# A change to a kernel

A Trainium2 kernel in Tile for eight cores. Each change is traced through the code before it is run; then its result is given, and at the end why.

## The inputs

From the reference program:

~~~python
kernel_name = 'mk_sandwich_d1_jaxref_r8_185eba'
~~~

The reference program's inputs, by name, type and shape, before any split over the cores:

~~~text
L0_attn_x: bfloat16 [8, 512, 128]
L0_attn_ln1_w: bfloat16 [128]
L0_attn_Wq: bfloat16 [128, 128]
L0_attn_Wk: bfloat16 [128, 128]
L0_attn_Wv: bfloat16 [128, 128]
L0_attn_rel_bias: bfloat16 [32, 16]
L0_attn_scale: bfloat16 [16]
L0_attn_Wo: bfloat16 [128, 128]
L0_attn_ln2_w: bfloat16 [128]
L0_attn_W1: bfloat16 [128, 512]
L0_attn_W2: bfloat16 [512, 128]
L0_ffn_router_w: bfloat16 [8, 128]
L0_ffn_gate_w: bfloat16 [8, 352, 128]
L0_ffn_up_w: bfloat16 [8, 352, 128]
L0_ffn_down_w: bfloat16 [8, 128, 352]
~~~

## The kernel

This version passes the check below.

~~~python
import math
from contextlib import ExitStack
import ml_dtypes
import numpy as np
from concourse import bass, mybir
from concourse.libnrt import (
    PhysicalAddress,
    get_dma_mask_from_physical,
    logical_to_physical_core_id,
)
BF = mybir.dt.bfloat16
F32 = mybir.dt.float32
AF = mybir.ActivationFunctionType
ALU = mybir.AluOpType
AX = mybir.AxisListType
ET = mybir.EngineType
CORES = ("core_a", "core_b", "hbm")
NSYNC = mybir.DependencyInfo(mybir.DependencyClass.NoSync, mybir.DependencyReason.DATA)
def input_shard_spec():
    return {
        "L0_attn_x": (CORES, None, None),
        "L0_ffn_gate_w": (CORES, None, None),
        "L0_ffn_up_w": (CORES, None, None),
        "L0_ffn_down_w": (CORES, None, None),
    }
def _bucket(d):
    if d < 16:
        return d
    return min(16 + int(np.float32(np.log(np.float32(d) / np.float32(16))) / np.float32(math.log(8.0)) * np.float32(16)), 31)
C_ID, C_BLK, C_SEL0, C_MASK = 0, 128, 256, 384
C_END = 388
def _consts():
    a = np.zeros((128, C_END), np.float32)
    p = np.arange(128)
    a[p, C_ID + p] = 1.0
    a[:, C_BLK:C_BLK + 128] = (p[:, None] // 8 == p[None, :] // 8)
    for c in range(4):
        a[:, C_MASK + c] = (p // 8) % 4 == c
    a[:, C_SEL0] = 1.0
    b = np.zeros((32, 256), np.float32)
    for i in range(256):
        b[_bucket(i + 1), i] += 1.0
        b[31, i] -= 1.0
    return [v.astype(ml_dtypes.bfloat16) for v in (a, b)]
def kernel(tc, ins, outs):
    nc = tc.nc
    x = ins["L0_attn_x"]
    out = outs[0]
    ca, cb = _consts()
    ca_d = nc.inline_tensor(ca, name="ca_d")
    cb_d = nc.inline_tensor(cb, name="cb_d")
    def raw(i):
        return i.ins if hasattr(i, "ins") else i
    def dep(frm, to):
        tc.add_manual_dep(raw(frm), raw(to).name, NSYNC, reason="order")
    es = ExitStack()
    with es:
        cp = es.enter_context(tc.sbuf_pool(name="cp", bufs=1))
        wk = es.enter_context(tc.sbuf_pool(name="wk", bufs=2))
        pp = es.enter_context(tc.sbuf_pool(name="pp", bufs=8))
        dr = es.enter_context(tc.tile_pool(name="dr", bufs=1, space=bass.MemoryType.DRAM))
        es2 = ExitStack()
        ps_m = es2.enter_context(tc.psum_pool(name="ps_m", bufs=3))
        ps_s = es2.enter_context(tc.psum_pool(name="ps_s", bufs=2))
        ps_y = es2.enter_context(tc.psum_pool(name="ps_y", bufs=1))
        misc = [ps_m]
        def mtile(shape, dt=F32):
            return misc[0].tile(shape, dt, name="mm", tag="m")
        mine = cp.tile([128, 1152], BF, name="mine")
        every = cp.tile([128, 8, 1152], BF, name="every")
        gb = [cp.tile([128, 8, 256], BF, name=f"gb{h}") for h in range(2)]
        tcc = es.enter_context(tc.collective(replica_groups=[list(range(8))], shared_outs=[every[:], gb[0][:], gb[1][:]], sems=3))
        nc.scalar.preload_act_table_set("natural_log_exp_and_others")
        xs = cp.tile([128, 4, 128], BF, name="xs")
        nc.sync.dma_start(out=xs[:].rearrange("p (h t) d -> p h (t d)", h=2), in_=x[0, :, :].rearrange("(h p t) d -> p h (t d)", h=2, t=2))
        sc32 = cp.tile([32, 16], BF, name="sc32")
        nc.scalar.dma_start(out=sc32[:], in_=ins["L0_attn_scale"][:].partition_broadcast(32))
        relb = cp.tile([32, 16], BF, name="relb")
        nc.scalar.dma_start(out=relb[:], in_=ins["L0_attn_rel_bias"][:, :])
        cst = cp.tile([128, C_END], BF, name="cst")
        nc.sync.dma_start(out=cst[:], in_=ca_d[:, :])
        oh = cp.tile([32, 256], BF, name="oh")
        nc.sync.dma_start(out=oh[:], in_=cb_d[:, :])
        wqkv = cp.tile([128, 3, 128], BF, name="wqkv")
        ln1 = cp.tile([128, 1], BF, name="ln1")
        sch = cp.tile([128, 1], BF, name="sch")
        nc.gpsimd.dma_start(out=ln1[:], in_=ins["L0_attn_ln1_w"][:].unsqueeze(1))
        nc.gpsimd.dma_start(out=wqkv[:, 0, :], in_=ins["L0_attn_Wq"][:, :])
        nc.gpsimd.dma_start(out=wqkv[:, 1, :], in_=ins["L0_attn_Wk"][:, :])
        nc.gpsimd.dma_start(out=sch[:], in_=ins["L0_attn_scale"][:].unsqueeze(1).broadcast_to([16, 8]))
        nc.gpsimd.dma_start(out=wqkv[:, 2, :], in_=ins["L0_attn_Wv"][:, :])
        ga = cp.tile([128, 3, 128], BF, name="ga")
        ua = cp.tile([128, 3, 128], BF, name="ua")
        da = cp.tile([128, 352], BF, name="da")
        wo = cp.tile([128, 128], BF, name="wo")
        w1 = cp.tile([128, 512], BF, name="w1")
        w2 = cp.tile([128, 4, 128], BF, name="w2")
        ln2 = cp.tile([128, 1], BF, name="ln2")
        rw = cp.tile([8, 128], BF, name="rw")
        fm = cp.tile([128, 8], F32, name="fm")
        eps6 = cp.tile([128, 1], F32, name="eps6")
        halfm = cp.tile([128, 2], F32, name="halfm")
        vx = cp.tile([128, 4, 16, 9], BF, name="vx")
        fsb = cp.tile([16, 384], BF, name="fsb")
        fdr = dr.tile([16, 384], BF, name="fdr")
        ee = cp.tile([128, 16, 384], BF, name="ee")
        rbs = cp.tile([32, 16], F32, name="rbs")
        rbh = cp.tile([32, 2, 16], BF, name="rbh")
        st = cp.tile([128, 4, 6], F32, name="st")
        mv = cp.tile([128, 4, 2], F32, name="mv")
        vv = cp.tile([128, 2, 4], F32, name="vv")
        rab = cp.tile([128, 2, 4], F32, name="rab")
        xn = cp.tile([128, 4, 128], BF, name="xn")
        xl = cp.tile([128, 4, 128], F32, name="xl")
        xlb = cp.tile([128, 4, 128], BF, name="xlb")
        xnT = cp.tile([128, 512], BF, name="xnT")
        xr = cp.tile([128, 512], BF, name="xr")
        qn = cp.tile([128, 512], BF, name="qn")
        kn = cp.tile([128, 512], BF, name="kn")
        ktm = cp.tile([128, 4, 512], BF, name="ktm")
        ident = cst[:, C_ID:C_ID + 128]
        blk1 = cst[:, C_BLK:C_BLK + 128]
        perm = lambda a: a.rearrange("b (j c) -> b c j", c=4)
        fap = fdr[:]
        def rev(kb, n):
            a = xnT[:]
            return bass.AP(a.tensor, a.offset + kb * 128 + 127, [list(a.ap[0]), [128, n], [-1, 128]])
        def bns(hf):
            for t in range(2):
                nc.vector.bn_stats(out=st[:, hf * 2 + t, :], in_=xs[:, hf * 2 + t, :])
        def stats(hf):
            bns(hf)
            stats2(hf)
        def stats2(hf):
            for t in range(2):
                nc.vector.bn_aggr(out=mv[:, hf * 2 + t, :], in_=st[:, hf * 2 + t, :])
            h2 = slice(hf * 2, hf * 2 + 2)
            nc.vector.tensor_scalar(out=vv[:, 0, h2], in0=mv[:, h2, 1], scalar1=1.0 + 1e-6, scalar2=1e-11, op0=ALU.mult, op1=ALU.add)
            nc.vector.tensor_scalar(out=vv[:, 1, h2], in0=mv[:, h2, 1], scalar1=1e-5, scalar2=None, op0=ALU.add)
            nc.scalar.activation(out=vv[:, :, h2], in_=vv[:, :, h2], func=AF.Ln)
            nc.scalar.activation(out=rab[:, :, h2], in_=vv[:, :, h2], func=AF.Exp, scale=-0.5)
        def normx(hf):
            for t in range(2):
                b = hf * 2 + t
                nc.vector.tensor_scalar(out=xn[:, b, :], in0=xs[:, b, :], scalar1=mv[:, b, 0:1], scalar2=rab[:, 0, b:b + 1], op0=ALU.subtract, op1=ALU.mult)
            xnp = mtile([128, 2, 128], BF)
            for t in range(2):
                nc.tensor.transpose(out=xnp[:, t, :], in_=xn[:, hf * 2 + t, :], identity=ident)
            return xnp
        def evacx(hf, xnp):
            hs = slice(hf * 256, hf * 256 + 256)
            nc.vector.tensor_scalar(out=xnT[:, hs].rearrange("p (q t) -> p t q", t=2), in0=xnp[:], scalar1=fm[:, 4:5], scalar2=None, op0=ALU.mult)
        def proj(hf):
            hs = slice(hf * 256, hf * 256 + 256)
            qk = ps_s.tile([128, 2, 512], F32, name="ss", tag="s")
            nc.tensor.matmul(out=qk[:, 0, 0:256], lhsT=wqkv[:, 0, :], rhs=xnT[:, hs], start=True, stop=True)
            nc.tensor.matmul(out=qk[:, 0, 256:512], lhsT=wqkv[:, 1, :], rhs=rev(hf * 2, 2), start=True, stop=True)
            sq = wk.tile([128, 512], BF, name="sq")
            nc.scalar.activation(out=sq[:], in_=qk[:, 0, :], func=AF.Square)
            nc.tensor.matmul(out=qk[:, 1, :], lhsT=blk1, rhs=sq[:], start=True, stop=True)
            rr = wk.tile([128, 512], F32, name="rr")
            nc.scalar.activation(out=rr[:], in_=qk[:, 1, :], func=AF.Ln, bias=eps6[:])
            nc.scalar.activation(out=rr[:], in_=rr[:], func=AF.Exp, scale=-0.5)
            return qk, rr
        def qkn(hf, qk, rr):
            hs = slice(hf * 256, hf * 256 + 256)
            nc.vector.tensor_tensor(out=kn[:, hs], in0=qk[:, 0, 256:512], in1=rr[:, 256:512], op=ALU.mult)
            nc.vector.scalar_tensor_tensor(out=qn[:, hs], in0=qk[:, 0, 0:256], scalar=fm[:, 6:7], in1=rr[:, 0:256], op0=ALU.mult, op1=ALU.mult)
            for c in range(4):
                nc.vector.tensor_scalar(out=ktm[:, c, hs], in0=kn[:, hs], scalar1=fm[:, c:c + 1], scalar2=None, op0=ALU.mult)
        def vproj(hf):
            hs = slice(hf * 256, hf * 256 + 256)
            nc.vector.tensor_copy(out=xr[:, hs].rearrange("p (n k) -> p n k", n=2), in_=rev(hf * 2, 2))
            v_ps = mtile([128, 2, 128])
            for t in range(2):
                nc.tensor.matmul(out=v_ps[:, t, :], lhsT=xr[:, (hf * 2 + t) * 128:(hf * 2 + t + 1) * 128], rhs=wqkv[:, 2, :], start=True, stop=True)
            return v_ps
        def vevac(hf, v_ps):
            nc.vector.tensor_copy(out=vx[:, hf * 2:hf * 2 + 2, :, 0:8], in_=v_ps[:].rearrange("p k (h d) -> p k h d", h=16))
        ms_ = es.enter_context(tc.manual_schedule(engines={ET.DVE, ET.PE, ET.Activation}))
        if True:
            nc.vector.memset(eps6[:], 1e-6)
            nc.vector.memset(halfm[:], -0.5)
            nc.vector.memset(vx[:], 1.0)
            nc.vector.memset(fsb[:, 0:128], 0.0)
            stats(0)
            nc.vector.tensor_tensor(out=rbs[:].rearrange("b (c j) -> b c j", c=4), in0=perm(relb[:]), in1=perm(sc32[:]), op=ALU.mult)
            nc.vector.tensor_copy(out=rbh[:, 0, :], in_=rbs[:])
            nc.vector.tensor_tensor(out=rbh[:, 1, :], in0=rbs[:], in1=rbh[:, 0, :], op=ALU.subtract)
            fps = mtile([16, 256])
            for i in range(2):
                nc.tensor.matmul(out=fps[:], lhsT=rbh[:, i, :], rhs=oh[:], start=i == 0, stop=i == 1)
            nc.scalar.activation(out=fsb[:, 128:384], in_=fps[:], func=AF.Exp)
            nc.sync.dma_start(out=fdr[:], in_=fsb[:])
            for c in range(4):
                src = bass.AP(fap.tensor, fap.offset + c * 4 * 384, [[1, 128], [384, 4], [1, 256]])
                nc.sync.dma_start(out=ee[:, c * 4:c * 4 + 4, 0:256], in_=src)
                nc.gpsimd.tensor_copy(out=ee[:, c * 4:c * 4 + 4, 256:384], in_=ee[:, c * 4:c * 4 + 4, 0:128])
            xnp0 = normx(0)
            nc.vector.tensor_copy(out=fm[:, 4:5], in_=ln1[:])
            bns(1)
            evacx(0, xnp0)
            stats2(1)
            qk0, rr0 = proj(0)
            nc.vector.tensor_copy(out=fm[:, 0:4], in_=cst[:, C_MASK:C_MASK + 4])
            nc.vector.tensor_copy(out=fm[:, 6:7], in_=sch[:])
            xnp1 = normx(1)
            v0 = vproj(0)
            evacx(1, xnp1)
            vevac(0, v0)
            qkn(0, qk0, rr0)
            qk1, rr1 = proj(1)
            v1 = vproj(1)
            vevac(1, v1)
        kv1 = lambda: qkn(1, qk1, rr1)
        nc.gpsimd.dma_start(out=wo[:], in_=ins["L0_attn_Wo"][:, :])
        nc.gpsimd.dma_start(out=w1[:], in_=ins["L0_attn_W1"][:, :])
        nc.gpsimd.dma_start(out=w2[:], in_=ins["L0_attn_W2"][:, :].rearrange("(c p) d -> p c d", p=128))
        nc.gpsimd.dma_start(out=ln2[:], in_=ins["L0_attn_ln2_w"][:].unsqueeze(1))
        for t, n in ((ga, "gate_w"), (ua, "up_w")):
            w = ins["L0_ffn_" + n]
            nc.gpsimd.dma_start(out=t[:, 0:2, :], in_=w[0, 0:256, :].rearrange("(c p) h -> p c h", p=128))
            nc.gpsimd.dma_start(out=t[0:96, 2, :], in_=w[0, 256:352, :])
        nc.gpsimd.dma_start(out=da[:], in_=ins["L0_ffn_down_w"][0, :, :])
        nc.gpsimd.dma_start(out=rw[:], in_=ins["L0_ffn_router_w"][:, :])
        for t in range(4):
            nc.gpsimd.tensor_scalar(out=xl[:, t, :], in0=xs[:, t, :], scalar1=mv[:, t, 0:1], scalar2=rab[:, 1, t:t + 1], op0=ALU.subtract, op1=ALU.mult)
        nc.gpsimd.tensor_copy(out=xlb[:], in_=xl[:])
        nc.gpsimd.memset(mine[:, 1024:1152], 0.0)
        nc.gpsimd.memset(mine[:, 352:384], 0.0)
        nc.gpsimd.memset(mine[:, 736:768], 0.0)
        x1 = cp.tile([128, 4, 128], F32, name="x1")
        rT = cp.tile([128, 8], BF, name="rT")
        last_exp = []
        def weights():
            for i, t in ((0, ga), (1, ua)):
                wp = mtile([128, 384], BF)
                for c in range(3):
                    n = 128 if c < 2 else 96
                    nc.tensor.transpose(out=wp[:, c * 128:c * 128 + n], in_=t[0:n, c, :], identity=ident[0:n, 0:n])
                nc.vector.tensor_copy(out=mine[:, i * 384:i * 384 + 352], in_=wp[:, 0:352])
                yield
            wp = mtile([128, 384], BF)
            for c in range(3):
                n = 128 if c < 2 else 96
                nc.tensor.transpose(out=wp[0:n, c * 128:c * 128 + 128], in_=da[:, c * 128:c * 128 + n], identity=ident)
            nc.vector.tensor_copy(out=mine[:, 768:1024], in_=wp[:, 0:256])
            nc.vector.tensor_copy(out=mine[0:96, 1024:1152], in_=wp[0:96, 256:384])
            inc = tcc.remote_dma_broadcast_einops(every[:], mine[:], remote_sem=tcc.sems[0], repeat="R p f -> S p R f")
            tcc.wait_inc(tcc.sems[0], inc, acquire=[every[:]])
            yield
            nc.vector.tensor_copy(out=fm[:, 5:6], in_=ln2[:])
            rtp = mtile([128, 8], BF)
            nc.tensor.transpose(out=rtp[:], in_=rw[:], identity=ident[0:8, 0:8])
            nc.vector.tensor_copy(out=rT[:], in_=rtp[:])
            yield
        def ln_stats(srcs, tag):
            n = len(srcs)
            s6 = wk.tile([128, 2, 6], F32, name="s6" + tag)
            m2 = wk.tile([128, 2, 2], F32, name="m2" + tag)
            ve = wk.tile([128, 2], F32, name="ve" + tag)
            rs = wk.tile([128, 2], F32, name="rs" + tag)
            for t in range(n):
                nc.vector.bn_stats(out=s6[:, t, :], in_=srcs[t])
            for t in range(n):
                nc.vector.bn_aggr(out=m2[:, t, :], in_=s6[:, t, :])
            nc.vector.tensor_scalar(out=ve[:, 0:n], in0=m2[:, 0:n, 1], scalar1=1e-5, scalar2=None, op0=ALU.add)
            nc.gpsimd.tensor_tensor(out=rs[:, 0:n], in0=ve[:, 0:n], in1=halfm[:, 0:n], op=ALU.pow)
            return m2, rs
        R0 = (384, [(0, 0, 256, 0), (1, 128, 128, 256)])
        R1 = (512, [(0, 0, 256, 0), (1, 0, 256, 256)])
        R2 = (384, [(2, 0, 256, 0), (3, 128, 128, 256)])
        tiles = [(hf, w, parts, c, jp) for hf, (w, parts) in ((0, R0), (1, R1), (1, R2)) for c in range(4) for jp in range(2)]
        pts = {}
        sps = {}
        yps = {}
        first = {}
        def S(n):
            hf, w, parts, c, jp = tiles[n]
            sp = ps_s.tile([128, 2, 512], F32, name="ss", tag="s")
            sps[n] = sp
            q0 = hf * 256
            for (kb, qo, m, col) in parts:
                for jj in range(2):
                    j = jp * 2 + jj
                    nc.tensor.matmul(out=sp[:, jj, col:col + m], lhsT=ktm[32 * j:32 * j + 32, c, kb * 128:(kb + 1) * 128],
                                     rhs=qn[32 * j:32 * j + 32, q0 + qo:q0 + qo + m], start=True, stop=True, tile_position=(32 * j, 0))
        def EX(n):
            w = tiles[n][1]
            pt = pp.tile([128, 2, 512], BF, name="pt", tag="pt")
            pts[n] = pt
            last_exp[:] = [nc.scalar.activation(out=pt[:, :, :w], in_=sps[n][:, :, :w], func=AF.Exp)]
        def EM(n):
            hf, w, parts, c, jp = tiles[n]
            pt = pts[n]
            ei = c * 4 + jp * 2
            if w == 384:
                nc.vector.tensor_tensor(out=pt[:, :, 0:384], in0=pt[:, :, 0:384], in1=ee[:, ei:ei + 2, :], op=ALU.mult)
            else:
                nc.vector.tensor_tensor(out=pt[:, :, 256:384], in0=pt[:, :, 256:384], in1=ee[:, ei:ei + 2, 128:256], op=ALU.mult)
        def acc_mm(hf, o, l, r):
            mm = nc.tensor.matmul(out=o, lhsT=l, rhs=r, start=hf not in first, stop=False, skip_group_check=True)
            if hf not in first:
                first[hf] = mm
            else:
                dep(mm, first[hf])
        def PV(n):
            hf, w, parts, c, jp = tiles[n]
            if hf not in yps:
                yps[hf] = ps_y.tile([128, 2, 16, 9], F32, name="yp", tag="yp")
            for (kb, qo, m, col) in parts:
                for b in range(m // 128):
                    for jj in range(2):
                        h = 4 * (jp * 2 + jj) + c
                        acc_mm(hf, yps[hf][:, qo // 128 + b, h, :], pts[n][:, jj, col + b * 128:col + (b + 1) * 128], vx[:, kb, h, :])
            if n == 7:
                for kb in range(4):
                    acc_mm(0, yps[0][:, 0, :, :].rearrange("p h d -> p (h d)"), cst[:, C_SEL0:C_SEL0 + 128], vx[:, kb, :, :].rearrange("p h d -> p (h d)"))
        xhTs, lgs, mxs, dgs = {}, {}, {}, {}
        def post(hf):
            yp = yps[hf]
            b2 = slice(hf * 2, hf * 2 + 2)
            rd = wk.tile([128, 2, 16], F32, name="rd")
            nc.vector.reciprocal(out=rd[:], in_=yp[:, :, :, 8])
            yy = wk.tile([128, 2, 16, 8], BF, name="yy")
            nc.vector.tensor_tensor(out=yy[:], in0=yp[:, :, :, 0:8], in1=rd[:].unsqueeze(3).broadcast_to([128, 2, 16, 8]), op=ALU.mult)
            yield
            yt_ps = mtile([128, 256], BF)
            for t in range(2):
                nc.tensor.transpose(out=yt_ps[:, t * 128:(t + 1) * 128], in_=yy[:, t, :, :].rearrange("p h d -> p (h d)"), identity=ident)
            yT = wk.tile([128, 256], BF, name="yT")
            nc.vector.tensor_copy(out=yT[:], in_=yt_ps[:])
            yield
            y2t_ps = mtile([128, 256])
            for t in range(2):
                nc.tensor.matmul(out=y2t_ps[:, t:256:2], lhsT=xlb[:, hf * 2 + t, :], rhs=ident, start=t == 0, stop=False, skip_group_check=True)
            nc.tensor.matmul(out=y2t_ps[:], lhsT=wo[:], rhs=yT[:], start=False, stop=True, skip_group_check=True)
            y2T = wk.tile([128, 256], BF, name="y2T")
            nc.scalar.activation(out=y2T[:], in_=y2t_ps[:], func=AF.Copy, scale=fm[:, 5:6])
            o_ps = mtile([128, 2, 128])
            for t in range(2):
                nc.tensor.matmul(out=o_ps[:, t, :], lhsT=yT[:, t:256:2], rhs=wo[:], start=True, stop=True)
            yield
            hT = wk.tile([128, 4, 256], BF, name="hT")
            y2 = wk.tile([128, 2, 128], F32, name="y2")
            ssq = wk.tile([128, 2], F32, name="ssq")
            junk = wk.tile([128, 2, 128], F32, name="junk")
            r2 = wk.tile([128, 2], F32, name="r2")
            nc.vector.tensor_tensor(out=y2[:], in0=o_ps[:], in1=xl[:, b2, :], op=ALU.add)
            for t in range(2):
                nc.vector.scalar_tensor_tensor(out=junk[:, t, :], in0=y2[:, t, :], scalar=1.0 / 128, in1=y2[:, t, :], op0=ALU.mult, op1=ALU.mult, accum_out=ssq[:, t:t + 1])
            for g in range(2):
                h_ps = mtile([128, 2, 256])
                for i in range(2):
                    ch = g * 2 + i
                    nc.tensor.matmul(out=h_ps[:, i, :], lhsT=w1[:, ch * 128:(ch + 1) * 128], rhs=y2T[:], start=True, stop=True)
                if g == 1:
                    nc.scalar.activation(out=hT[:, g * 2:g * 2 + 2, :], in_=h_ps[:], func=AF.Relu)
                else:
                    nc.vector.tensor_scalar(out=hT[:, g * 2:g * 2 + 2, :], in0=h_ps[:], scalar1=0.0, scalar2=None, op0=ALU.max)
                yield
            nc.vector.tensor_scalar(out=ssq[:], in0=ssq[:], scalar1=1e-6, scalar2=None, op0=ALU.add)
            nc.gpsimd.tensor_tensor(out=r2[:], in0=ssq[:], in1=halfm[:], op=ALU.pow)
            aa = wk.tile([128, 2, 128], F32, name="aa")
            xm = wk.tile([128, 2, 128], F32, name="xm")
            xhl = wk.tile([128, 2, 2, 128], BF, name="xhl")
            lg = wk.tile([128, 2, 8], F32, name="lg")
            mx = wk.tile([128, 2, 8], F32, name="mx")
            xhT = wk.tile([128, 2, 2, 128], BF, name="xhT")
            xhTs[hf], lgs[hf], mxs[hf] = xhT, lg, mx
            z_ps = mtile([128, 2, 128])
            for t in range(2):
                for ch in range(4):
                    nc.tensor.matmul(out=z_ps[:, t, :], lhsT=hT[:, ch, t:256:2], rhs=w2[:, ch, :], start=ch == 0, stop=ch == 3)
            yield
            for t in range(2):
                nc.vector.scalar_tensor_tensor(out=aa[:, t, :], in0=z_ps[:, t, :], scalar=r2[:, t:t + 1], in1=y2[:, t, :], op0=ALU.mult, op1=ALU.add)
            m2, rs = ln_stats([aa[:, t, :] for t in range(2)], "a")
            yield
            for t in range(2):
                nc.vector.tensor_scalar(out=aa[:, t, :], in0=aa[:, t, :], scalar1=m2[:, t, 0:1], scalar2=None, op0=ALU.subtract)
            for t in range(2):
                nc.vector.scalar_tensor_tensor(out=x1[:, hf * 2 + t, :], in0=aa[:, t, :], scalar=rs[:, t:t + 1], in1=xs[:, hf * 2 + t, :], op0=ALU.mult, op1=ALU.add)
            m2, rs = ln_stats([x1[:, hf * 2 + t, :] for t in range(2)], "b")
            yield
            for t in range(2):
                nc.vector.tensor_scalar(out=xm[:, t, :], in0=x1[:, hf * 2 + t, :], scalar1=m2[:, t, 0:1], scalar2=None, op0=ALU.subtract)
            for t in range(2):
                nc.vector.tensor_scalar(out=xhl[:, t, 0, :], in0=xm[:, t, :], scalar1=rs[:, t:t + 1], scalar2=None, op0=ALU.mult)
            xht_ps = mtile([128, 2, 2, 128], BF)
            for t in range(2):
                nc.vector.scalar_tensor_tensor(out=xhl[:, t, 1, :], in0=xm[:, t, :], scalar=rs[:, t:t + 1], in1=xhl[:, t, 0, :], op0=ALU.mult, op1=ALU.subtract)
            for i in range(2):
                for t in range(2):
                    nc.tensor.transpose(out=xht_ps[:, i, t, :], in_=xhl[:, t, i, :], identity=ident)
            nc.vector.tensor_copy(out=xhT[:], in_=xht_ps[:])
            yield
            l_ps = mtile([128, 2, 8])
            for t in range(2):
                for i in range(2):
                    nc.tensor.matmul(out=l_ps[:, t, :], lhsT=xhT[:, i, t, :], rhs=rT[:], start=i == 0, stop=i == 1)
            nc.vector.tensor_copy(out=lg[:], in_=l_ps[:])
            for t in range(2):
                nc.vector.max(out=mx[:, t, :], in_=lg[:, t, :])
            dl = wk.tile([128, 2, 8], F32, name="dl")
            nc.vector.tensor_tensor(out=dl[:], in0=lg[:], in1=mx[:, :, 0:1].broadcast_to([128, 2, 8]), op=ALU.subtract)
            yield
            ex = wk.tile([128, 2, 8], F32, name="ex")
            th = wk.tile([128, 2, 8], F32, name="th")
            nc.scalar.activation(out=th[:], in_=dl[:], func=AF.Tanh, scale=0.5)
            dn = wk.tile([128, 2, 8], F32, name="dn")
            nc.vector.tensor_scalar(out=dn[:], in0=th[:], scalar1=-1.0, scalar2=1.0, op0=ALU.mult, op1=ALU.add)
            nc.vector.reciprocal(out=dn[:], in_=dn[:])
            nc.vector.scalar_tensor_tensor(out=ex[:], in0=th[:], scalar=1.0, in1=dn[:], op0=ALU.add, op1=ALU.mult)
            sm = wk.tile([128, 2], F32, name="sm")
            nc.vector.tensor_reduce(out=sm[:], in_=ex[:], axis=AX.X, op=ALU.add)
            mk = wk.tile([128, 2, 8], F32, name="mk")
            for t in range(2):
                nc.vector.scalar_tensor_tensor(out=mk[:, t, :], in0=lg[:, t, :], scalar=mx[:, t, 1:2], in1=ex[:, t, :], op0=ALU.is_ge, op1=ALU.mult)
            rsm = wk.tile([128, 2], F32, name="rsm")
            nc.vector.reciprocal(out=rsm[:], in_=sm[:])
            wts = wk.tile([128, 2, 8], BF, name="wts")
            nc.vector.tensor_tensor(out=wts[:], in0=mk[:], in1=rsm[:].unsqueeze(2).broadcast_to([128, 2, 8]), op=ALU.mult)
            dg = wk.tile([128, 2, 8, 128], BF, name="dg")
            dgs[hf] = dg
            for t in range(2):
                nc.gpsimd.affine_select(out=dg[:, t, :, :], in_=wts[:, t, :].unsqueeze(2).broadcast_to([128, 8, 128]), pattern=[[0, 8], [-1, 128]],
                                        compare_op=ALU.is_equal, fill=0.0, base=0, channel_multiplier=1)
            yield
        obs = [cp.tile([128, 2, 128], BF, name=f"ob{h}") for h in range(2)]
        def moe(hf):
            xr_ = xhTs[hf][:, 0, :, :].rearrange("p t k -> p (t k)")
            ob = obs[hf]
            acc = ps_a.tile([128, 2, 128], F32, name="acc")
            hhs = {}
            mos = {}
            mss = {}
            fst = {}
            def gu(p):
                g = ps_g.tile([128, 2, 256], F32, name="g")
                u = ps_u.tile([128, 2, 256], F32, name="u")
                ch = [((2 * p + i) // 3, (2 * p + i) % 3) for i in range(2)]
                for i, (e, c) in enumerate(ch):
                    nc.tensor.matmul(out=g[:, i, :], lhsT=every[:, e, c * 128:(c + 1) * 128], rhs=xr_, start=True, stop=True)
                for i, (e, c) in enumerate(ch):
                    nc.tensor.matmul(out=u[:, i, :], lhsT=every[:, e, 384 + c * 128:384 + (c + 1) * 128], rhs=xr_, start=True, stop=True)
                sg = wk.tile([128, 2, 256], BF, name="sg", bufs=4)
                nc.scalar.activation(out=sg[:], in_=g[:], func=AF.Silu)
                hh = wk.tile([128, 2, 256], BF, name="hh", bufs=5)
                hhs[p] = hh
                if p % 4 == 2:
                    ub = wk.tile([128, 2, 256], BF, name="ub", bufs=2)
                    nc.scalar.activation(out=ub[:], in_=u[:], func=AF.Copy)
                    nc.gpsimd.tensor_tensor(out=hh[:], in0=ub[:], in1=sg[:], op=ALU.mult)
                else:
                    nc.vector.tensor_tensor(out=hh[:], in0=u[:], in1=sg[:], op=ALU.mult)
            def mo(e, c):
                n = 128 if c < 2 else 96
                if c == 0:
                    mos[e] = ps_o.tile([128, 2, 128], F32, name="mo")
                q = e * 3 + c
                for t in range(2):
                    mm = nc.tensor.matmul(out=mos[e][:, t, :], lhsT=hhs[q // 2][0:n, q % 2, t * 128:(t + 1) * 128], rhs=every[0:n, e, 768 + c * 128:768 + (c + 1) * 128],
                                          start=(c == 0 and t == 0), stop=(c == 2), skip_group_check=True)
                    if c == 0 and t == 0:
                        fst[e] = mm
                    elif c == 0:
                        dep(mm, fst[e])
            def ms(e):
                m = wk.tile([128, 2, 128], BF, name="ms", bufs=8)
                mss[e] = m
                nc.scalar.activation(out=m[:], in_=mos[e][:], func=AF.Copy)
            def accu(e):
                for t in range(2):
                    mm = nc.tensor.matmul(out=acc[:, t, :], lhsT=dgs[hf][:, t, e, :], rhs=mss[e][:, t, :], start="a" not in fst, stop=(e == 7), skip_group_check=True)
                    if "a" not in fst:
                        fst["a"] = mm
                    elif e == 0:
                        dep(mm, fst["a"])
            for p in range(14):
                if p < 12:
                    gu(p)
                m = p - 2
                if m >= 0:
                    r, e0 = m % 3, 2 * (m // 3)
                    if r == 0:
                        mo(e0, 0)
                        mo(e0, 1)
                    elif r == 1:
                        mo(e0, 2)
                        ms(e0)
                    else:
                        mo(e0 + 1, 0)
                        mo(e0 + 1, 1)
                        mo(e0 + 1, 2)
                        ms(e0 + 1)
                        accu(e0)
                    if r == 0 and e0 > 0:
                        accu(e0 - 1)
                yield
            accu(7)
            yield
            un = wk.tile([128, 2, 128], F32, name="un")
            m2, rs = ln_stats([acc[:, t, :] for t in range(2)], "c")
            for t in range(2):
                nc.vector.tensor_scalar(out=un[:, t, :], in0=acc[:, t, :], scalar1=m2[:, t, 0:1], scalar2=None, op0=ALU.subtract)
            for t in range(2):
                nc.vector.scalar_tensor_tensor(out=ob[:, t, :], in0=un[:, t, :], scalar=rs[:, t:t + 1], in1=x1[:, hf * 2 + t, :], op0=ALU.mult, op1=ALU.add)
            send(hf, ob)
            yield
        def send(hf, ob):
            obf = ob[:].rearrange("p t d -> p (t d)")
            for arm in tc.SwitchCoreId([ET.Pool, ET.SP], n=512):
                rank = arm.logical % 8
                me = int(arm) % 128
                if rank == 0:
                    tot = 0
                    for r in range(1, 8):
                        s = logical_to_physical_core_id(arm.logical + r, arm.node_id_4, trn_type="TRN2")
                        tot += bin(get_dma_mask_from_physical(s, me)).count("1")
                    nc.sync.dma_start(out=out[0, hf * 256:(hf + 1) * 256, :].rearrange("(p t) d -> p (t d)", t=2), in_=obf)
                    tcc.wait_inc(tcc.sems[1 + hf], tot, acquire=[gb[hf][:]])
                    nc.sync.dma_start(out=out[1:8, hf * 256:(hf + 1) * 256, :].rearrange("r (p t) d -> p r (t d)", t=2), in_=gb[hf][:, 1:8, :])
                else:
                    dst = logical_to_physical_core_id(arm.logical - rank, arm.node_id_4, trn_type="TRN2")
                    pa = PhysicalAddress.from_phys(dst)
                    tcc.remote_dma(gb[hf][:, rank, :], obf, remote_sem=tcc.sems[1 + hf], pid=pa.pnc, routing_id=pa.rid,
                                   dma_engine_mask=get_dma_mask_from_physical(me, dst))
        def adv(g, n=1):
            for _ in range(n):
                next(g, None)
        W = weights()
        P0 = None
        for k in range(24):
            S(k)
            EX(k)
            if k >= 1:
                EM(k - 1)
            if k == 8:
                PV(5)
                PV(6)
            elif k == 9:
                PV(7)
            elif k == 10:
                pass
            elif k >= 3:
                PV(k - 3)
            if k == 2:
                kv1()
            if 5 <= k <= 8:
                adv(W)
            if k == 9:
                P0 = post(0)
            if k >= 10 and k <= 18:
                adv(P0)
            if k == 19:
                adv(P0)
        EM(23)
        for n in (21, 22, 23):
            PV(n)
        es2.close()
        def pool(n, b):
            return es.enter_context(tc.psum_pool(name=n, bufs=b, reuse_waits="tile"))
        misc[0] = pool("ps_m2", 2)
        ps_o = pool("ps_o", 1)
        ps_a = pool("ps_a", 1)
        ps_g = pool("ps_g", 2)
        ps_u = pool("ps_u", 2)
        P1 = post(1)
        adv(P1)
        adv(P0)
        M0 = moe(0)
        for m in range(14):
            adv(M0)
            adv(P1)
        M1 = moe(1)
        adv(M1)
        adv(M0)
        adv(M1)
        adv(M0)
        for m in range(20):
            adv(M1)
~~~

## The check

Each version is built for the chip and then run in the instruction-level simulator with its race detector on. The run must end, and the outputs must be finite and agree with the reference within bounds. A version can fail by a data race, a semaphore race, a deadlock, NaN or inf, wrong values, a read of memory that it has not written, or a refusal by the build. The simulator fills memory that was never written with NaN and refuses most reads of bytes that still belong to an earlier tile. Tile gives a tile its slot at its first write; tiles of one tag take their slots in the order in which the code first writes them, while other ready work may be reordered; a deadlock over slots is found when the kernel is built. The race detector takes semaphore waits and drains, with what follows from them, as order. Queue order serves between TensorE's matmuls and transposes, except in the row-tile case below; on another engine it does not order a compute instruction's write after an earlier compute instruction's read, whatever the distance. It also counts as data races, when nothing orders them, two engines on one PSUM bank and 32-partition quadrant, reads included; two matmuls from different row tiles of one tiling mode into one bank and quadrant; and two Pool instructions in which different Q7 cores both read or both write the same 16 partitions, the cores being counted from each operand's start partition. A wait on an engine's compute instruction covers its earlier compute instructions. Most reads of SBUF or PSUM bytes last written under another tensor's name are refused, padding included.

## Change 1, to the kernel above

~~~diff
--- before.py
+++ after.py
@@ -103,7 +103,8 @@
         vx = cp.tile([128, 4, 16, 9], BF, name="vx")
         fsb = cp.tile([16, 384], BF, name="fsb")
         fdr = dr.tile([16, 384], BF, name="fdr")
-        ee = cp.tile([128, 16, 384], BF, name="ee")
+        ee = cp.tile([128, 16, 256], BF, name="ee")
+        qm = cp.tile([128, 2, 4, 256], BF, name="qm")
         rbs = cp.tile([32, 16], F32, name="rbs")
         rbh = cp.tile([32, 2, 16], BF, name="rbh")
         st = cp.tile([128, 4, 6], F32, name="st")
@@ -152,22 +153,46 @@
             nc.vector.tensor_scalar(out=xnT[:, hs].rearrange("p (q t) -> p t q", t=2), in0=xnp[:], scalar1=fm[:, 4:5], scalar2=None, op0=ALU.mult)
         def proj(hf):
             hs = slice(hf * 256, hf * 256 + 256)
-            qk = ps_s.tile([128, 2, 512], F32, name="ss", tag="s")
-            nc.tensor.matmul(out=qk[:, 0, 0:256], lhsT=wqkv[:, 0, :], rhs=xnT[:, hs], start=True, stop=True)
-            nc.tensor.matmul(out=qk[:, 0, 256:512], lhsT=wqkv[:, 1, :], rhs=rev(hf * 2, 2), start=True, stop=True)
+            qk = mtile([128, 512])
+            nc.tensor.matmul(out=qk[:, 0:256], lhsT=wqkv[:, 0, :], rhs=xnT[:, hs], start=True, stop=True)
+            nc.tensor.matmul(out=qk[:, 256:512], lhsT=wqkv[:, 1, :], rhs=rev(hf * 2, 2), start=True, stop=True)
             sq = wk.tile([128, 512], BF, name="sq")
-            nc.scalar.activation(out=sq[:], in_=qk[:, 0, :], func=AF.Square)
-            nc.tensor.matmul(out=qk[:, 1, :], lhsT=blk1, rhs=sq[:], start=True, stop=True)
+            nc.scalar.activation(out=sq[:], in_=qk[:], func=AF.Square)
+            sm_ = ps_y.tile([128, 512], F32, name="qs", tag="yp")
+            nc.tensor.matmul(out=sm_[:], lhsT=blk1, rhs=sq[:], start=True, stop=True)
             rr = wk.tile([128, 512], F32, name="rr")
-            nc.scalar.activation(out=rr[:], in_=qk[:, 1, :], func=AF.Ln, bias=eps6[:])
+            nc.scalar.activation(out=rr[:], in_=sm_[:], func=AF.Ln, bias=eps6[:])
             nc.scalar.activation(out=rr[:], in_=rr[:], func=AF.Exp, scale=-0.5)
             return qk, rr
-        def qkn(hf, qk, rr):
+        def qkn(hf, qk, rr, part=0):
             hs = slice(hf * 256, hf * 256 + 256)
-            nc.vector.tensor_tensor(out=kn[:, hs], in0=qk[:, 0, 256:512], in1=rr[:, 256:512], op=ALU.mult)
-            nc.vector.scalar_tensor_tensor(out=qn[:, hs], in0=qk[:, 0, 0:256], scalar=fm[:, 6:7], in1=rr[:, 0:256], op0=ALU.mult, op1=ALU.mult)
-            for c in range(4):
+            def ktmask(c):
                 nc.vector.tensor_scalar(out=ktm[:, c, hs], in0=kn[:, hs], scalar1=fm[:, c:c + 1], scalar2=None, op0=ALU.mult)
+            def knorm():
+                nc.vector.tensor_tensor(out=kn[:, hs], in0=qk[:, 256:512], in1=rr[:, 256:512], op=ALU.mult)
+            def qnorm():
+                nc.vector.scalar_tensor_tensor(out=qn[:, hs], in0=qk[:, 0:256], scalar=fm[:, 6:7], in1=rr[:, 0:256], op0=ALU.mult, op1=ALU.mult)
+                for j in range(4):
+                    p4 = slice(32 * j, 32 * j + 32)
+                    if hf == 0 and j >= 2:
+                        nc.scalar.activation(out=qm[p4, hf, j, :], in_=qn[p4, hs], func=AF.Copy)
+                    else:
+                        nc.vector.tensor_copy(out=qm[p4, hf, j, :], in_=qn[p4, hs])
+            if hf == 0:
+                qnorm()
+                knorm()
+                for c in range(4):
+                    ktmask(c)
+            else:
+                qnorm()
+                yield
+                knorm()
+                yield
+                for c in range(4):
+                    ktmask(c)
+                    if c % 2:
+                        yield
+            yield
         def vproj(hf):
             hs = slice(hf * 256, hf * 256 + 256)
             nc.vector.tensor_copy(out=xr[:, hs].rearrange("p (n k) -> p n k", n=2), in_=rev(hf * 2, 2))
@@ -183,6 +208,7 @@
             nc.vector.memset(halfm[:], -0.5)
             nc.vector.memset(vx[:], 1.0)
             nc.vector.memset(fsb[:, 0:128], 0.0)
+            nc.vector.memset(qm[:], 0.0)
             stats(0)
             nc.vector.tensor_tensor(out=rbs[:].rearrange("b (c j) -> b c j", c=4), in0=perm(relb[:]), in1=perm(sc32[:]), op=ALU.mult)
             nc.vector.tensor_copy(out=rbh[:, 0, :], in_=rbs[:])
@@ -194,8 +220,7 @@
             nc.sync.dma_start(out=fdr[:], in_=fsb[:])
             for c in range(4):
                 src = bass.AP(fap.tensor, fap.offset + c * 4 * 384, [[1, 128], [384, 4], [1, 256]])
-                nc.sync.dma_start(out=ee[:, c * 4:c * 4 + 4, 0:256], in_=src)
-                nc.gpsimd.tensor_copy(out=ee[:, c * 4:c * 4 + 4, 256:384], in_=ee[:, c * 4:c * 4 + 4, 0:128])
+                nc.sync.dma_start(out=ee[:, c * 4:c * 4 + 4, :], in_=src)
             xnp0 = normx(0)
             nc.vector.tensor_copy(out=fm[:, 4:5], in_=ln1[:])
             bns(1)
@@ -208,11 +233,11 @@
             v0 = vproj(0)
             evacx(1, xnp1)
             vevac(0, v0)
-            qkn(0, qk0, rr0)
+            list(qkn(0, qk0, rr0))
             qk1, rr1 = proj(1)
             v1 = vproj(1)
             vevac(1, v1)
-        kv1 = lambda: qkn(1, qk1, rr1)
+        kv1 = qkn(1, qk1, rr1)
         nc.gpsimd.dma_start(out=wo[:], in_=ins["L0_attn_Wo"][:, :])
         nc.gpsimd.dma_start(out=w1[:], in_=ins["L0_attn_W1"][:, :])
         nc.gpsimd.dma_start(out=w2[:], in_=ins["L0_attn_W2"][:, :].rearrange("(c p) d -> p c d", p=128))
@@ -267,37 +292,40 @@
             nc.vector.tensor_scalar(out=ve[:, 0:n], in0=m2[:, 0:n, 1], scalar1=1e-5, scalar2=None, op0=ALU.add)
             nc.gpsimd.tensor_tensor(out=rs[:, 0:n], in0=ve[:, 0:n], in1=halfm[:, 0:n], op=ALU.pow)
             return m2, rs
-        R0 = (384, [(0, 0, 256, 0), (1, 128, 128, 256)])
-        R1 = (512, [(0, 0, 256, 0), (1, 0, 256, 256)])
-        R2 = (384, [(2, 0, 256, 0), (3, 128, 128, 256)])
-        tiles = [(hf, w, parts, c, jp) for hf, (w, parts) in ((0, R0), (1, R1), (1, R2)) for c in range(4) for jp in range(2)]
+        units = []
+        for hf in range(2):
+            if hf:
+                for kb in range(2):
+                    units += [(hf, kb, c) for c in range(4)]
+            for c in (0, 2):
+                units += [(hf, 2 * hf, c), (hf, 2 * hf, c + 1), (hf, 2 * hf + 1, c)]
         pts = {}
         sps = {}
         yps = {}
         first = {}
         def S(n):
-            hf, w, parts, c, jp = tiles[n]
+            hf, kb, c = units[n]
             sp = ps_s.tile([128, 2, 512], F32, name="ss", tag="s")
             sps[n] = sp
-            q0 = hf * 256
-            for (kb, qo, m, col) in parts:
-                for jj in range(2):
-                    j = jp * 2 + jj
-                    nc.tensor.matmul(out=sp[:, jj, col:col + m], lhsT=ktm[32 * j:32 * j + 32, c, kb * 128:(kb + 1) * 128],
-                                     rhs=qn[32 * j:32 * j + 32, q0 + qo:q0 + qo + m], start=True, stop=True, tile_position=(32 * j, 0))
+            for i in range(2):
+                if kb == 2 * hf + 1:
+                    nc.tensor.matmul(out=sp[:, i, :], lhsT=ktm[:, c + i, kb * 128:(kb + 1) * 128], rhs=qm[:, hf, :, 128:256], start=True, stop=True)
+                else:
+                    nc.tensor.matmul(out=sp[:, i, :], lhsT=ktm[:, c, kb * 128:(kb + 1) * 128], rhs=qm[:, hf, 2 * i:2 * i + 2, :], start=True, stop=True)
         def EX(n):
-            w = tiles[n][1]
-            pt = pp.tile([128, 2, 512], BF, name="pt", tag="pt")
+            pt = pp.tile([128, 1024], BF, name="pt", tag="pt")
             pts[n] = pt
-            last_exp[:] = [nc.scalar.activation(out=pt[:, :, :w], in_=sps[n][:, :, :w], func=AF.Exp)]
+            last_exp[:] = [nc.scalar.activation(out=pt[:], in_=sps[n][:].rearrange("p a b -> p (a b)"), func=AF.Exp)]
         def EM(n):
-            hf, w, parts, c, jp = tiles[n]
+            hf, kb, c = units[n]
             pt = pts[n]
-            ei = c * 4 + jp * 2
-            if w == 384:
-                nc.vector.tensor_tensor(out=pt[:, :, 0:384], in0=pt[:, :, 0:384], in1=ee[:, ei:ei + 2, :], op=ALU.mult)
-            else:
-                nc.vector.tensor_tensor(out=pt[:, :, 256:384], in0=pt[:, :, 256:384], in1=ee[:, ei:ei + 2, 128:256], op=ALU.mult)
+            if kb == 2 * hf + 1:
+                nc.vector.tensor_tensor(out=pt[:].rearrange("p (h q) -> p h q", h=8), in0=pt[:].rearrange("p (h q) -> p h q", h=8), in1=ee[:, c * 4:c * 4 + 8, 0:128], op=ALU.mult)
+            elif kb == 2 * hf:
+                nc.vector.tensor_tensor(out=pt[:].rearrange("p (h q) -> p h q", h=4), in0=pt[:].rearrange("p (h q) -> p h q", h=4), in1=ee[:, c * 4:c * 4 + 4, :], op=ALU.mult)
+            elif kb == 1:
+                p3 = pt[:].rearrange("p (h q) -> p h q", h=4)[:, :, 0:128]
+                nc.vector.tensor_tensor(out=p3, in0=p3, in1=ee[:, c * 4:c * 4 + 4, 128:256], op=ALU.mult)
         def acc_mm(hf, o, l, r):
             mm = nc.tensor.matmul(out=o, lhsT=l, rhs=r, start=hf not in first, stop=False, skip_group_check=True)
             if hf not in first:
@@ -305,15 +333,16 @@
             else:
                 dep(mm, first[hf])
         def PV(n):
-            hf, w, parts, c, jp = tiles[n]
+            hf, kb, c = units[n]
             if hf not in yps:
                 yps[hf] = ps_y.tile([128, 2, 16, 9], F32, name="yp", tag="yp")
-            for (kb, qo, m, col) in parts:
-                for b in range(m // 128):
-                    for jj in range(2):
-                        h = 4 * (jp * 2 + jj) + c
-                        acc_mm(hf, yps[hf][:, qo // 128 + b, h, :], pts[n][:, jj, col + b * 128:col + (b + 1) * 128], vx[:, kb, h, :])
-            if n == 7:
+            for i in range(8):
+                if kb == 2 * hf + 1:
+                    b, h = 1, 4 * (i % 4) + c + i // 4
+                else:
+                    b, h = i % 2, 4 * (i // 2) + c
+                acc_mm(hf, yps[hf][:, b, h, :], pts[n][:, i * 128:(i + 1) * 128], vx[:, kb, h, :])
+            if n == 5:
                 for kb in range(4):
                     acc_mm(0, yps[0][:, 0, :, :].rearrange("p h d -> p (h d)"), cst[:, C_SEL0:C_SEL0 + 128], vx[:, kb, :, :].rearrange("p h d -> p (h d)"))
         xhTs, lgs, mxs, dgs = {}, {}, {}, {}
@@ -531,32 +560,37 @@
                 next(g, None)
         W = weights()
         P0 = None
-        for k in range(24):
+        for k in range(20):
             S(k)
             EX(k)
+            if k == 2:
+                adv(kv1)
             if k >= 1:
                 EM(k - 1)
-            if k == 8:
+            if k == 6:
+                PV(3)
+                PV(4)
+            elif k == 7:
                 PV(5)
+            elif k == 8:
+                pass
+            elif k == 9:
                 PV(6)
-            elif k == 9:
                 PV(7)
-            elif k == 10:
-                pass
+            elif k >= 10:
+                PV(k - 2)
             elif k >= 3:
                 PV(k - 3)
-            if k == 2:
-                kv1()
+            if k in (4, 6, 7, 8):
+                adv(kv1)
             if 5 <= k <= 8:
                 adv(W)
-            if k == 9:
+            if k == 8:
                 P0 = post(0)
-            if k >= 10 and k <= 18:
+            if k >= 8:
                 adv(P0)
-            if k == 19:
-                adv(P0)
-        EM(23)
-        for n in (21, 22, 23):
+        EM(19)
+        for n in (18, 19):
             PV(n)
         es2.close()
         def pool(n, b):
~~~

### Trace

1. The diff in order.
   - `ee` shrinks to `[128,16,256]`, and `qm` `[128,2,4,256]` BF is new.
   - `proj` moves `qk` to tag "m" (one bank) and the sum of squares to `sm_` under tag "yp".
   - `qkn` becomes a generator that also fills `qm`. `qm` gets a zero memset.
   - The Pool copy into `ee[..., 256:384]` goes, and the DMA fills all of `ee`.
   - `list(qkn(0, ...))` drains half 0, and `kv1` is the generator for half 1.
   - `units` replaces `tiles`. `S`, `EX`, `EM` and `PV` are reindexed, with full 128-row matmuls and no `tile_position`.
   - The main loop has 20 trips, with new places for `PV`, `kv1` and `P0`.

2. Space. `ee` loses 16·128·2 = 4096 B per partition and `qm` adds 2·4·256·2 = 4096 B. `pt` stays at 2048 B. PSUM: `ps_m` 3 banks, `ps_s` 2×2, `ps_y` 1, which is 8 as before. `qk` is 512·4 = 2048 B, one bank. `sm_` is also one bank, and `yp` (288·4 = 1152 B) pads to one. The sums close.

3. Does tag "m" deadlock now that `qk` lives there until `qkn`? First writes run fps, xnp0, qk0, xnp1, v0, qk1, v1, then the `weights` tiles.
   - xnp1 needs fps released, by the Exp into `fsb`, which is earlier.
   - v0 needs xnp0 released, by `evacx(0, xnp0)`, earlier.
   - qk1 needs a slot while qk0, xnp1 and v0 are the latest holders. `evacx(1, xnp1)`, `vevac(0, v0)` and `list(qkn(0, qk0, rr0))` all stand before `proj(1)`.
   - v1 and the `wp` of k=5 take slots whose readers also come earlier. qk1 is held until `knorm` at k=4, before `adv(W)` at k=5.

   Every release precedes the write that needs it in program order, so no cycle forms on the manually scheduled queues.

4. Tag "yp", one slot. Its order is sm_(0), sm_(1), yps[0], yps[1]. sm_(0) is read by the Ln of `proj(0)`, issued before `proj(1)`. sm_(1) is read before the loop. yps[0] first appears at k=3. yps[1] first appears at `PV(6)`, k=9, and `post(0)` makes its first advance at k=8, tracing both reads of `yp` (`rd`, `yy`). The slot is released by earlier instructions.

5. Is `qm` complete before it is read? `nc.vector.memset(qm[:], 0.0)` writes all of it. `qnorm` then writes `qm[p4, hf, j, :]` on partitions 32j to 32j+31, with ACT taking j=2,3 of half 0. Start partitions 64 and 96 are multiples of 32, and both sides are bf16 SBUF. Memset, qn write, ACT copy and PE read are on tracked tiles, so Tile places the semaphores. Half 1 is filled at k=2, and its first reader is `S(6)` at k=6. Zeros stay off the diagonal, so no NaN enters the 128-row product.

6. `kv1` trips: k=2 qnorm, k=4 knorm, k=6 masks 0 and 1, k=7 masks 2 and 3, k=8 the trailing yield. ktm columns 256 to 511 are first read where kb≥2 in half 1. Half 0 has 6 units (0..5), kb 0 and 1 of half 1 give 6..13, then 14..19. `S(14)` at k=14 is well after k=7. Half 0 runs to its end inside `list`.

7. Values of `S`. Mask c keeps partitions with (p//8)%4==c, so over 128 rows, `ktm[:, c]` times `qm[:, hf, j]` leaves head 4j+c only, the old 32-row product. Unit 0 (0,0,0): i=0 gives j=0,1 and i=1 gives j=2,3, so flat column j·256+q. Diagonal unit 2 (0,1,0): `qm[:, hf, :, 128:256]` is 4×128 = 512 columns, flat i·512+j·128+q for mask c+i. Each output is 512 fp32, one bank. A 3-D moving operand against a flat output already appears in the K projection with `rev`.

8. `EM`. For kb=2hf the view `[4,256]` meets `ee[:, c*4+j, 0:256]`, in which query block 0 meets the diagonal band and block 1 the next. For kb=2hf+1 the view `[8,128]` meets `ee[:, c*4:c*4+8, 0:128]`, index (c+i)·4+j, bytes equal to the removed duplicate. For half 1, kb=1, only q 0..127 meets `128:256`, as R1 did; kb=0 takes none, as before. The last unit 19 is (1,3,2), indices 8 to 15, in range. The Pool copy had no other reader.

9. `PV`. Else branch: block i is j=i//2, query block i%2, giving b=i%2, h=4(i//2)+c. Diagonal: j=i%4, mask c+i//4, giving b=1, h=4(i%4)+c+i//4. Both match step 7. Half 0 covers all 16 heads in both b. The first accumulation matmul alone has start, and `dep` ties later ones to it; per the Trainium skill's PSUM page, a start clears the bank's written bits, so the leftovers of `sm_` are overwritten rather than added to. `n == 5` is half 0's last unit.

10. Loop calls: PV 0,1,2 at k=3..5; 3,4 at k=6; 5 at k=7; none at 8; 6,7 at 9; 8..17 at k=10..19; 18,19 after. Each unit runs once, after its `EM(k-1)`: PV(8) at k=10 follows EM(8) at k=9. At most four `pt` tiles await PV, with eight slots.

11. `post(0)` now advances at k=8..19, twelve times for eleven yields, so the Tanh stage runs at k=18 among Exps. Does the table switch harm? The Trainium skill's ScalarE activation page says a back-end pass puts a load before activations needing one, so it costs time only. `fm[:, 5:6]` and `rT` come from `weights` at k=8, ahead of `adv(P0)` in that trip and of their uses. `post` releases its "m" tiles in program order, and `wk` holds two of each tag for the two halves. The later `adv(P0)` is a no-op, and `dgs[0]` exists before `moe(0)`.

12. After `es2.close()` the bank layout is unchanged, and `adv(P1)` still traces the reads of yps[1] before any new pool tile is written. Semaphores and remote DMAs are untouched. The new `qk` operands on DVE take one PSUM input each, with `rr` in SBUF.

13. The forecast is a pass. The riskiest new access is `qk1` held in tag "m" across the start of the loop; `adv(kv1)` at k=4, ahead of the `wp` tiles from k=5, closes it. The next riskiest is the reuse of "yp", closed by the first `adv(P0)` at k=8 before `PV(6)` at k=9. What doubt remains is a builder rule that the lines do not show.

Verdict before the run: it passes the check (chance of passing: 87 in 100).

### Result

The version passed the check.

## Why change 1 passed

A near version deadlocked:

~~~text
concourse.bass_interp.DeadlockException: Deadlock detected!
Tile yp_414 (needed by I-415, InstMatmult from kernel.py::330) is waiting for a slot of tag 'yp' (without tag= or offset=, a tile's tag is its name) of pool 'ps_y' (bufs=1); all of that tag's slots are held by yp_310.
If the tiles on a line above must be live at the same time, raise bufs= for their tag or give some of them another tag.
Core 0, ins I-416, InstMatmult from kernel.py::330 deadlocked waiting for instruction I-415, InstMatmult from kernel.py::330 to start in instruction I-416
[cut]
~~~

From that version to this one:

~~~diff
--- before.py
+++ after.py
@@ -574,6 +574,9 @@
                 PV(5)
             elif k == 8:
+                pass
+            elif k == 9:
                 PV(6)
-            elif k >= 9:
+                PV(7)
+            elif k >= 10:
                 PV(k - 2)
             elif k >= 3:
~~~

The easiest place to break is the single bank of tag `yp` (`bufs=1`). `PV(6)` is the first half-1 unit, and through `if hf not in yps:` it creates and writes `yps[1]`. That write needs `yps[0]` released, which needs its last readers, `reciprocal(out=rd[:], in_=yp[:, :, :, 8])` and the `yy` multiply in `post(0)`.

Here `P0 = post(0)` and the first `adv(P0)` come at the end of trip k=8, where the PV branch is `pass`. `PV(6)` follows at k=9, after both reads.

In the near version k=8 runs `PV(6)` in the PV branch, which stands before `if k == 8: P0 = post(0)` in the trip. The write to the second `yp` therefore precedes the reads that free the first. The message fits: `yp_414` waits for a slot while "all of that tag's slots are held by yp_310". `yp_310` is `yps[0]`, since the sums under that tag carry the name `qs` and only two tiles there are named `yp`.

The deciding rule is the check's: Tile gives a slot at first write. PE and DVE are also under `tc.manual_schedule`, so each keeps its written order, and that closes the loop: in trip k=8 the `rT` copy of `weights()` stands on DVE before the reads of `yps[0]`, and it needs the `rtp` transpose, which stands on PE behind the blocked matmul. A matmul behind the blocked one is named as stuck too.

The trace in hindsight. The forecast was right. Step 4 decided it: `yps[1]` first at `PV(6)`, k=9, after `post(0)` first advances at k=8; the near version's deadlock confirms that this order matters.

Step 10's "At most four `pt` tiles await PV" holds: at k=5, `EX(5)` precedes `PV(2)`, so units 2 to 5 wait, and at k=9, after the `pass` of k=8, `EX(9)` precedes `PV(6)`, so units 6 to 9 wait; no trip has more than four.

The pass settles the doubts on tag `m`, `qm` and the flat `qk` operands for the simulator; the chip is not run.

To carry over. When work under a one-slot PSUM tag is rescheduled in a manually scheduled loop, check inside each trip that the old tile's last reads are written before the call that first writes the next tile.
